# Normalised graph convolution followed by a top-two expert feed-forward layer

A Trainium2 kernel in Tile, and a series of changes to it. Each change is traced through the code, then its result is given.

The kernel normalises and projects the node features, and `parts` splits each scaled result into a high and a low half in `hp2`. The first `NDT` destination tiles are summed densely: `counts` builds an adjacency tile from one-hot matmuls, and `sums` multiplies it into a `ps_o` bank. The last `NGT` tiles are summed from gathered rows: `fetch` loads `rows`, `g_hot` builds one-hots on the scalar engine, and `g_sums` accumulates into the single `ps_g` bank. `node` turns each finished bank into rows of `x1_d` and `stat` collects their statistics, interleaved by the step number `q` in a hand-ordered loop, with tracked tile dependencies supplying the waits. A routing phase then picks two experts, an `otherwise` loop recomputes everything if `g_check` raised `bad_i`, and the last phase runs `layer_1` and `layer_2` over groups of up to four tiles.

## The inputs

The reference program's inputs, by name, type and shape:

~~~text
x: float32 [6250, 256]
src: int32 [206250]
dst: int32 [206250]
L0_gnn_W: float32 [256, 256]
L0_gnn_b: float32 [256]
L0_gnn_prelu_a: float32 [256]
L0_ffn_Wr: float32 [256, 8]
L0_ffn_br: float32 [8]
L0_ffn_W1: float32 [8, 256, 512]
L0_ffn_b1: float32 [8, 512]
L0_ffn_W2: float32 [8, 512, 256]
L0_ffn_b2: float32 [8, 256]
L0_ffn_gamma: float32 [256]
L0_ffn_beta: float32 [256]
~~~

## The kernel

This version passes the check below. Parts that the changes do not touch are left out, as marked.

~~~python
import itertools
import math
from contextlib import ExitStack
import concourse.bass as bass
import concourse.tile as tile
from concourse import mybir
from concourse.bass import ds
from concourse.masks import make_identity
from concourse._compat import with_exitstack
F32 = mybir.dt.float32
BF16 = mybir.dt.bfloat16
F32R = mybir.dt.float32r
F16 = mybir.dt.float16
I32 = mybir.dt.int32
I16 = mybir.dt.int16
AF = mybir.ActivationFunctionType
OP = mybir.AluOpType
AX = mybir.AxisListType
DVE = mybir.EngineType.DVE
SP = mybir.EngineType.SP
ACT = mybir.EngineType.Activation
P = 128
FAR = 16383
LN_EPS = 1e-5
TOP_K = 2
CAPACITY_FACTOR = 1.25
PE = mybir.EngineType.PE
POOL = mybir.EngineType.Pool
# ... lines 29 to 47 left out
):
    nc = tc.nc
    N, D = x.shape
    (E,) = src.shape
    NE, _, FF = w1.shape
    NT = -(-N // P)
    ND = D // P
    NF = FF // P
    NCH = -(-E // P)
    NSB = -(-NCH // P)
    NPAD = NT * P
    NC = -(-NPAD // (2 * P))
    NPR = NC * P
    PK = 2 * NT
    TB = 7
    WP = 5
    WE = 512
    mu = 2.0 * E / N
    spans = [
        (max(0, int(j * mu - 6 * math.sqrt(j * mu))),
         min(WE, P + int(j * mu + 6 * math.sqrt(j * mu)))) for j in range(WP)
    ]
    whole = [(0, WE)] * WP
    assert NT % TB == 0 and D == 2 * P and N % 2 == 0 and PK <= P and E >= WE and NC % WP == 0
    NB_T = NT // TB
    QT = 4
    GC = 36
    GE = GC * P
    NQ = 14
    NGT = (NT - 4) * QT // (NQ + QT)
    NDT = NT - NGT
    G0 = NDT - 1 - -(-NGT * NQ // QT)
    GM = -(-GC // NQ)
    assert E >= GE and NQ > QT and G0 >= 2
    const = ctx.enter_context(tc.tile_pool(name="const", bufs=1))
    big = ctx.enter_context(tc.tile_pool(name="big", bufs=1))
    main = ExitStack()
    wide = main.enter_context(tc.tile_pool(name="wide", bufs=1))
    ap = main.enter_context(tc.tile_pool(name="ap", bufs=1))
    slots = main.enter_context(tc.tile_pool(name="slots", bufs=1))
    op2 = main.enter_context(tc.tile_pool(name="oh", bufs=2))
    dram = ctx.enter_context(tc.tile_pool(name="dram", bufs=1, space=bass.MemoryType.DRAM))
    def rows_of(i):
        return min(P, N - i * P)
    def node_rows(i):
        r = rows_of(i)
        return [(0, i * P, r)] + ([(r, 0, P - r)] if r < P else [])
    def bcast_row(pool, v, name, eng):
        t = pool.tile([P, v.shape[0]], F32, name=name)
        eng.dma_start(out=t, in_=v.partition_broadcast(P))
        return t
    NW = NC // WP
    WA = 3
    HG = 16
    def unit():
        return op2.tile([P, HG * (P + PK) // 2], F32, name="unit")
    assert HG * (P + PK) // 2 >= WP * P * 2
    HK = NT // 2
    assert NT == 2 * HK + 1
    dinv = big.tile([P, NT], F32, name="dinv")
    rs = big.tile([P, NT], F32, name="rs")
    sc = big.tile([P, NT], F32, name="sc")
    bad_i = big.tile([P, 1], I32, name="bad_i")
    mean2 = big.tile([P, NT], F32, name="mean2")
    rstd2 = big.tile([P, NT], F32, name="rstd2")
    hs_d = dram.tile([NPAD, D], F32, name="hs_d")
    hl_d = dram.tile([NPAD, 2 * D], F32, name="hl_d")
    tot = big.tile([P, 4], F32, name="tot")
    g_src = big.tile([P, NGT, GC], I32, name="g_src")
    g_dst = big.tile([P, NGT, GC], I32, name="g_dst")
    g_neg = g_dst.bitcast(F32)
    g_first = big.tile([P, NGT], F32, name="g_first")
    g_at = big.tile([P, NGT], I32, name="g_at")
    x1_d = dram.tile([NPAD, D], F32, name="x1_d")
    hp2 = [None] * NB_T
    pk_d = dram.tile([NSB * P * P, 2], F32, name="pk_d")
    ident_r = const.tile([P, P], F32R, name="ident_r")
    ident = ident_r.bitcast(F32)
    ident_b = const.tile([P, P], BF16, name="ident_b")
    iota_f = const.tile([P, P], F32, name="iota_f")
    ones = const.tile([P, P], F32, name="ones")
    acc = const.tile([P, D], F32, name="acc")
    back = const.tile([P, NE], F32, name="back")
    iota2 = wide.tile([P, P, 2], BF16, name="iota2")
    keyT = wide.tile([P, NPR], BF16, name="keyT")
    loT = wide.tile([P, NPR], BF16, name="loT")
    early = ap.tile([P, NT * P], F32, name="early", tag="a1")
    room = [0]
    def in_early(words, dtype):
        room[0] += words
        return early[:, room[0] - words : room[0]].bitcast(dtype)
    hk = []
    def h_room(i):
        t = ap.tile([P, NT * P], F32, name="hk", tag=f"a{i}")
        hk.append((i * HK, HK, t[:, : HK * D].rearrange("p (t d) -> p t d", d=D)))
    h_room(0)
    hk2 = wide.tile([P, 1, D], F32, name="hk2")
    def h_at(n, m=1):
        i = min(n // HK, 2)
        return hk[i][2][:, n - i * HK : n - i * HK + m, :]
    order = ExitStack()
    order.enter_context(tc.manual_schedule(engines={PE, DVE, ACT, SP, POOL}))
    with ExitStack() as ph:
        ep = ph.enter_context(tc.tile_pool(name="ep", bufs=1))
        wp = ph.enter_context(tc.tile_pool(name="wp", bufs=1))
        xt_ = ph.enter_context(tc.tile_pool(name="xt_", bufs=2))
        ps_t = ph.enter_context(tc.tile_pool(name="ps_t", bufs=2, space=bass.MemoryType.PSUM))
        ps_h = ph.enter_context(tc.tile_pool(name="ps_h", bufs=2, space=bass.MemoryType.PSUM))
        ps_k = ph.enter_context(tc.tile_pool(name="ps_k", bufs=1, space=bass.MemoryType.PSUM))
        ps_c = ph.enter_context(tc.tile_pool(name="ps_c", bufs=1, space=bass.MemoryType.PSUM))
# ... lines 158 to 160 left out
        edges = slots.tile([P, 2, NSB, P], I32, name="edges", tag="s1")
# ... lines 162 to 181 left out
        def x_load(i):
            if i % 2 == 0:
                x_two[0] = slots.tile([P, 2, TB, D], F32, name="xb", tag=f"s{2 + i // 2}")
# ... lines 185 to 195 left out
        w_sb = ep.tile([P, ND, D], F32, name="w_sb")
# ... lines 197 to 201 left out
        NG = NW * P
# ... lines 203 to 206 left out
        mean_m = ep.tile([P, P], F32, name="mean_m")
        nc.vector.memset(mean_m, 1.0 / D)
        ones_b = ep.tile([P, 1], BF16, name="ones_b")
        nc.vector.memset(ones_b, 1.0)
        ident_0 = ep.tile([P, P], F32, name="ident_0")
        make_identity(nc, ident_0)
        q_i = ep.tile([P, NC], I32, name="q_i")
# ... lines 214 to 220 left out
        gi = ep.tile([P, 2 * NGT + 1], I32, name="gi")
# ... lines 222 to 224 left out
        q_f = ep.tile([P, NC], F32, name="q_f")
        nc.vector.tensor_copy(q_f, q_i)
        q_a = ep.tile([P, NC], F32, name="q_a")
        nc.vector.tensor_scalar(q_a, q_f, -1.0, 0.5, op0=OP.mult, op1=OP.add)
        q_n = ep.tile([P, NC], F32, name="q_n")
# ... lines 230 to 233 left out
        g_before = ep.tile([P, NGT], F32, name="g_before")
        nc.vector.tensor_scalar(g_before, gi[:, NGT : 2 * NGT], float(NDT), None, op0=OP.is_lt)
        g_part = ep.tile([P, 1], F32, name="g_part")
# ... lines 237 to 240 left out
        base = ep.tile([P, NW, WP], F32, name="base")
# ... lines 242 to 246 left out
        none = ep.tile([P, NC], F32, name="none")
# ... lines 248 to 251 left out
        pw = ps_h.tile([P, 2, D], F32, name="p")
# ... lines 253 to 257 left out
        pcnt = ps_c.tile([P, P], F32, name="pcnt")
        s_f = ep.tile([P, NSB], F32, name="s_f")
# ... lines 260 to 271 left out
        st_f = ep.tile([P, NW], F32, name="st_f")
        st_i = ep.tile([P, NW], I32, name="st_i")
        st_a = ep.tile([P, NW, WP], F32, name="st_a")
# ... lines 275 to 277 left out
        pk = slots.tile([P, NSB, P, 2], F32, name="pk", tag="s0")
# ... lines 279 to 298 left out
        NH = -(-NT // 2)
        def h_step(m, between):
            if m < NH:
                nt = min(2, NT - 2 * m)
                pt = ps_t.tile([P, 2, ND, P], F32, name="pt")
# ... lines 304 to 309 left out
                xT = xt_.tile([P, 2, ND, P], F32, name="xT")
# ... lines 311 to 313 left out
            if m > 0:
                nt, xT = turned.pop(m - 1)
                p = ps_h.tile([P, 2, D], F32, name="p")
# ... lines 317 to 323 left out
        steps = iter(range(NH + 1))
        def h_some(n, between=lambda: None):
            for m in itertools.islice(steps, n):
                h_step(m, between)
                n -= 1
            return n == 0
        st = ep.tile([P, NT, 6], F32, name="st")
        def x_stats(i):
            for t in range(TB):
                nc.vector.bn_stats(st[:, i * TB + t, :], xbs[i][:, t, :])
        r_f = ep.tile([P, NC], F32, name="r_f")
        r_i = ep.tile([P, NC], I32, name="r_i")
# ... lines 336 to 370 left out
        def one_hots(u):
            if u * HG >= NDT * P // 2:
                return
            s = slice(u * HG, (u + 1) * HG)
            pair = []
            at, room_ = 0, unit().bitcast(BF16)
            for v, m in ((loT, P), (keyT, PK)):
                oh = room_[:, at : at + HG * m].rearrange("p (q m t) -> p q m t", m=m, t=2)
                at += HG * m
                nc.vector.tensor_tensor(
                    oh,
                    iota2[:, :m, :].unsqueeze(1).to_broadcast([P, HG // 2, m, 2]),
                    v[:, s].rearrange("p (q t) -> p q t", t=2).unsqueeze(2)
                    .to_broadcast([P, HG // 2, m, 2]),
                    OP.is_equal,
                )
                pair.append(oh)
            ohs[u] = pair
        ev = slots.tile([P, NPR, 2], BF16, name="ev", tag=f"s{NB_T - 1}")
        kts = {}
        def keys(w):
            key = kts[w] = wp.tile([P, WP, P], BF16, name="key")
            s = slice(w * WP, (w + 1) * WP)
            nc.vector.tensor_tensor(
                key, runs[w][:, :, :, 0], q_n[:, s].unsqueeze(2).to_broadcast([P, WP, P]),
                OP.subtract,
            )
        def turn_keys(w):
# ... lines 399 to 402 left out
            pks = [ps_k.tile([P, WP, P], BF16, name=f"pk{i}") for i in range(2)]
# ... lines 404 to 412 left out
        def key_hots(w):
            s = slice(w * WP, (w + 1) * WP)
            k = keyT.rearrange("s (p c) -> s p c", c=NC)[:, :, s]
            e = ev.rearrange("s (p c) j -> s p c j", c=NC)[:, :, s, :]
            nc.vector.tensor_scalar(e[:, :, :, 0], k, float(NT), None, op0=OP.is_lt)
            nc.vector.scalar_tensor_tensor(
                e[:, :, :, 1], k, float(2 * NT), e[:, :, :, 0], op0=OP.is_lt, op1=OP.subtract
            )
# ... lines 421 to 438 left out
        dm = ep.tile([P, NT], F32, name="dm")
        va = ep.tile([P, NT], F32, name="va")
        for w in range(NW):
# ... lines 442 to 452 left out
            if w + 1 == NW:
                nc.vector.reciprocal(rs, rs)
            h_some(2 if w + 1 < NW else 1)
            key_hots(w)
        pdeg = pcnt[:, NW : NW + NT]
        for n in range(NT):
            nc.tensor.matmul(
# ... lines 460 to 463 left out
        deg = ep.tile([P, NT], F32, name="deg")
        nc.vector.tensor_scalar(deg, pdeg, 1.0, None, op0=OP.add)
        nc.scalar.activation(dinv, deg, AF.Sqrt)
        nc.vector.reciprocal(dinv, dinv)
        nc.vector.tensor_tensor(sc, rs, dinv, OP.mult)
        def parts(n):
            i, t = divmod(n, TB)
            if t == 0:
                hp2[i] = slots.tile([P, TB, 2, D], F32R, name=f"hp{i}", tag=f"s{i}")
            h = h_at(n)[:, 0, :]
            s = sc[:, n : n + 1]
            hi, lo = (hp2[i][:, t, k, :] for k in range(2))
            nc.scalar.activation(hi, h, AF.Copy, scale=s)
            nc.vector.scalar_tensor_tensor(
                lo, h, s, hi.bitcast(F32), op0=OP.mult, op1=OP.subtract
            )
        ns = iter(range(NT))
        def some_parts(k):
            for n in itertools.islice(ns, k):
                parts(n)
# ... lines 484 to 488 left out
        pto = ps_h.tile([P, 2, D], F32, name="p")
        nc.tensor.matmul(pto[:NT, 0, :P], deg, ones, start=True, stop=True)
        tto = ep.tile([P, P], F32, name="tto")
        nc.scalar.copy(tto[:NT], pto[:NT, 0, :P])
        nc.tensor.matmul(pto[:, 1, :NGT], tto[:NT], g_before[:NT], start=True, stop=True)
        g_s = ep.tile([P, NGT], F32, name="g_s")
# ... lines 495 to 499 left out
    with main:
# ... lines 501 to 503 left out
        wr_sb = const.tile([P, ND, NE], F32, name="wr_sb")
        nc.sync.dma_start(out=wr_sb, in_=wr.rearrange("(k p) e -> p k e", p=P))
        np_ = main.enter_context(tc.tile_pool(name="np", bufs=3))
        sp_ = main.enter_context(tc.tile_pool(name="sp", bufs=2))
        gp = main.enter_context(tc.tile_pool(name="gp", bufs=6))
        og = main.enter_context(tc.tile_pool(name="og", bufs=2))
        ps_g = main.enter_context(tc.tile_pool(name="ps_g", bufs=1, space=bass.MemoryType.PSUM))
        ps_a = main.enter_context(tc.tile_pool(name="ps_a", bufs=4, space=bass.MemoryType.PSUM))
        ps_o = main.enter_context(tc.tile_pool(name="ps_o", bufs=3, space=bass.MemoryType.PSUM))
        BG = 4
        NBG = P // 2 // BG
        NHG = P // 2 // HG
        NBH = HG // BG
        tiles, pouts, xs, x1s = {}, {}, {}, {}
        def counts(n, b):
            if n >= NDT:
                return
            if b == 0:
                tiles[n] = ap.tile([P, NT, P], F32R, name="a_t", tag=f"a{n % 2}")
            pa = ps_a.tile([P, BG, 2, NT], F32, name="pa")
            for i in range(BG):
                w = n * (P // 2) + b * BG + i
                oh_lo, oh_key = ohs[w // HG]
                q, t = divmod(w % HG, 2)
                nc.tensor.matmul(
                    pa[:, i].rearrange("p j h -> p (j h)"), oh_lo[:, q, :, t],
                    oh_key[:, q, :, t], start=True, stop=True,
                )
            nc.scalar.copy(
                tiles[n][:, :, b * 2 * BG : (b + 1) * 2 * BG],
                pa.rearrange("p i j h -> p h (i j)"),
            )
        def own(n):
            a = tiles[n][:, n, :]
            nc.vector.tensor_tensor(a, a.bitcast(F32), ident, OP.add)
        def sums(n, h0, h1):
            if h0 == 0:
                pouts[n] = ps_o.tile([P, 2, D], F32, name="po")
            for h in range(h0, h1):
                g = (n + 1 + h) % NT
                nc.tensor.matmul(
                    pouts[n].rearrange("p k d -> p (k d)"), tiles[n][:, g, :],
                    hp2[g // TB][:, g % TB].rearrange("p k d -> p (k d)"),
                    start=(h == 0), stop=(h == NT - 1),
                )
        def load(n, name="xs"):
            xs[n] = np_.tile([P, D], F32, name=name, bufs=3 if name == "xs" else 1)
            for p0, r0, r in node_rows(n):
                nc.sync.dma_start(out=xs[n][p0 : p0 + r, :], in_=x[r0 : r0 + r, :])
        def node(n):
            x1 = sp_.tile([P, D], F32, name="x1")
            x1s[n] = x1
            nc.scalar.copy(x1, pouts[n][:, 0, :])
            nc.vector.tensor_tensor(x1, x1, pouts[n][:, 1, :], OP.add)
            nc.vector.scalar_tensor_tensor(
                x1, x1, dinv[:, n : n + 1], b_bc, op0=OP.mult, op1=OP.add
            )
            low = sp_.tile([P, D], F32, name="low")
            nc.vector.scalar_tensor_tensor(low, x1, 0.0, a_bc, op0=OP.min, op1=OP.mult)
            nc.vector.scalar_tensor_tensor(x1, x1, 0.0, low, op0=OP.max, op1=OP.add)
            nc.vector.tensor_tensor(x1, x1, xs.pop(n), OP.add)
            nc.sync.dma_start(out=x1_d[n * P : (n + 1) * P, :], in_=x1)
        def stat(n):
            x1 = x1s.pop(n)
            st = np_.tile([P, 6], F32, name="st2")
            mv = np_.tile([P, 2], F32, name="mv2")
            nc.vector.bn_stats(st, x1)
            nc.vector.bn_aggr(mv, st)
            r = rows_of(n)
            nc.vector.tensor_copy(mean2[:r, n : n + 1], mv[:r, 0:1])
            rs = rstd2[:, n : n + 1]
            nc.vector.tensor_scalar(rs[:r], mv[:r, 1:2], LN_EPS, None, op0=OP.add)
            nc.scalar.activation(rs[:r], rs[:r], AF.Sqrt)
            nc.vector.reciprocal(rs[:r], rs[:r])
            nc.vector.scalar_tensor_tensor(
                acc[:r], x1[:r], rs[:r], acc[:r], op0=OP.mult, op1=OP.add
            )
        def g_edges(g):
            if g >= NGT:
                return
            for v, t in ((src, g_src), (dst, g_dst)):
                nc.gpsimd.indirect_dma_start(
                    out=t[:, g, :], out_offset=None, in_=v.rearrange("(e o) -> e o", o=1),
                    in_offset=bass.IndirectOffsetOnAxis(ap=g_at[:, g : g + 1], axis=0),
                )
        def g_less(g):
            if g >= NGT:
                return
            nc.vector.scalar_tensor_tensor(
                g_neg[:, g, :], g_dst[:, g, :], -1.0,
                g_first[:, g : g + 1].to_broadcast([P, GC]), op0=OP.mult, op1=OP.add,
            )
        def g_check():
            least = np_.tile([P, 1], F32, name="least", bufs=1)
            nc.vector.tensor_reduce(least, keyT, AX.X, OP.min)
            nc.vector.tensor_scalar(tot[:, 1:2], least, 0.0, None, op0=OP.is_lt)
            some = sp_.tile([P, D], F32, name="low").bitcast(BF16)[:, : NGT * GC]
            flat = g_neg.rearrange("p g c -> p (g c)")
            nc.vector.tensor_scalar(some, flat, 0.5, None, op0=OP.is_lt)
            nc.vector.scalar_tensor_tensor(
                some, flat, 0.5 - P, some, op0=OP.is_gt, op1=OP.mult
            )
            nc.vector.tensor_reduce(tot[:, 2:3], some, AX.X, OP.add)
            nc.vector.tensor_tensor(tot[:, 2:3], tot[:, 3:4], tot[:, 2:3], OP.subtract)
            pt = ps_o.tile([P, 2, D], F32, name="po")[:, 0, :3]
            nc.tensor.matmul(pt, ones, tot[:, :3], start=True, stop=True)
            bad_f = np_.tile([P, 3], F32, name="bad_f", bufs=1)
            nc.vector.tensor_scalar(
                bad_f[:, 0:1], pt[:, 0:1], float(E + NPAD), None, op0=OP.not_equal
            )
            nc.vector.scalar_tensor_tensor(
                bad_f[:, 0:1], pt[:, 1:2], 0.5, bad_f[:, 0:1], op0=OP.is_gt, op1=OP.max
            )
            nc.vector.scalar_tensor_tensor(
                bad_f[:, 0:1], pt[:, 2:3], float(NGT * P), bad_f[:, 0:1],
                op0=OP.not_equal, op1=OP.max,
            )
            nc.vector.tensor_copy(bad_i, bad_f[:, 0:1])
        g_rows, g_hots, g_put = {}, {}, itertools.count()
        def fetch(n):
            for j in itertools.islice(g_put, n):
                if j < NGT * GC:
                    g_rows[j] = gp.tile([P, 2 * D], F32R, name="rows")
                    nc.gpsimd.indirect_dma_start(
                        out=g_rows[j], out_offset=None, in_=hl_d,
                        in_offset=bass.IndirectOffsetOnAxis(
                            ap=g_src[:, j // GC, j % GC : j % GC + 1], axis=0
                        ),
                    )
        def g_chunks(q):
            g, r = divmod(q, NQ)
            return g, range(r * GC // NQ, (r + 1) * GC // NQ) if 0 <= g < NGT else ()
        def g_hot(q):
            g, chunks = g_chunks(q)
            if not chunks:
                return
            oh = g_hots[q] = og.tile([P, GM, P], F32R, name="oh_g")
            for i, c in enumerate(chunks):
                nc.scalar.activation(oh[:, i, :], iota_f, AF.Abs, bias=g_neg[:, g, c : c + 1])
            oh = oh[:, : len(chunks), :]
            nc.scalar.activation(oh, oh.bitcast(F32), AF.Relu, scale=-1.0, bias=1.0)
        def g_sums(q):
            g, chunks = g_chunks(q)
            if not chunks:
                return
            n = NDT + g
            if chunks[0] == 0:
                pouts[n] = ps_g.tile([P, 2, D], F32, name="pg")
                nc.tensor.matmul(
                    pouts[n].rearrange("p k d -> p (k d)"), ident_r,
                    hp2[n // TB][:, n % TB].rearrange("p k d -> p (k d)"),
                    start=True, stop=False,
                )
            oh = g_hots.pop(q)
            for i, c in enumerate(chunks):
                nc.tensor.matmul(
                    pouts[n].rearrange("p k d -> p (k d)"), oh[:, i, :],
                    g_rows.pop(g * GC + c), start=False, stop=(c == GC - 1),
                )
            fetch(len(chunks))
        for n in range(3):
            load(n)
        def keep(i):
            nc.sync.dma_start(
                out=hl_d[i * TB * P : (i + 1) * TB * P, :].rearrange("(t p) d -> p t d", p=P),
                in_=hp2[i].rearrange("p t k d -> p t (k d)").bitcast(F32),
            )
        def counts_of(n, c):
            for b in range(NBH):
                counts(n, c * NBH + b)
# ... lines 674 to 696 left out
        for c in range(NHG):
            counts_of(1, c)
            one_hots(NHG + 2 + c) if c < 3 else None
        for g in range(3):
            g_edges(g)
        assert NHG == QT
        for n in range(1, NDT):
            for c in range(NHG):
                q = (n - G0) * NHG + c
                g_hot(q)
                one_hots((n + 1) * NHG + c + 1)
                for b in range(NBH):
                    counts(n + 1, c * NBH + b)
                sums(n, c * NT // NHG, (c + 1) * NT // NHG)
                done, since = divmod(q, NQ)
                done += NDT - 1
                if since == 0 and NDT <= done < NT:
                    node(done)
                if c == 1 and n > 0:
                    node(n - 1)
                    if n + 2 < NDT:
                        load(n + 2)
                if c == 2:
                    own(n)
                if since == 2 and NDT <= done < NT:
                    stat(done)
                if since == NQ - QT and NDT - 1 <= done < NT - 1:
                    load(done + 1, "xg")
                if c == 3 and n > 0:
                    stat(n - 1)
                g_sums(q)
                if since == 1 and q > 0:
                    g_edges(q // NQ + 3)
                if since == 9 and q > 0:
                    g_less(q // NQ + 3)
            if n == max(G0 - 2, 1):
                for g in range(3):
                    g_less(g)
                fetch(6)
            if n == NDT - 3:
                g_check()
        node(NDT - 1)
        if since < 2:
            stat(done)
        stat(NDT - 1)
        order.close()
    TN = 4
    AH = 3
    rest = NT % TN or TN
    groups = [(0, rest)] + [(t0, TN) for t0 in range(rest, NT, TN)]
    late = ctx.enter_context(tc.tile_pool(name="late", bufs=1))
    hp = ctx.enter_context(tc.tile_pool(name="hp", bufs=2))
    xp = ctx.enter_context(tc.tile_pool(name="xp", bufs=AH + 3))
    w1_sb = late.tile([P, TOP_K, ND, FF], F32, name="w1_sb")
    w2_sb = late.tile([P, TOP_K, NF, D], F32, name="w2_sb")
    b1_sb = late.tile([P, TOP_K, NF], F32, name="b1_sb")
    b2_sb = late.tile([P, D], F32, name="b2_sb")
    b2_t = late.tile([P, TOP_K, D], F32, name="b2_t")
    topw = late.tile([P, TOP_K], F32, name="topw")
    b1_r = late.tile([NE * NF, P], F32, name="b1_r")
    b1T = late.tile([P, NE * NF], F32, name="b1T")
    ahead = {}
    def take(i):
        yt = xp.tile([P, TN, D], F32, name="yt")
        xt = xp.tile([P, TN, D], F32, name="xt")
        xT = hp.tile([P, ND, TN * P], F32, name="xT2", bufs=AH + 1)
        ahead[i] = yt, xT, xt
        fill(i)
    def fill(i):
        t0, nt = groups[i]
        nc.sync.dma_start(
            out=ahead[i][2][:, :nt, :],
            in_=x1_d[t0 * P : (t0 + nt) * P, :].rearrange("(t p) d -> p t d", p=P),
        )
    def turn(i, ps_x, eng):
        t0, nt = groups[i]
        yt, xT, xt = ahead[i]
        px = ps_x.tile([P, ND, TN, P], F32, name="px")
        for t in range(nt):
            n = t0 + t
            eng.tensor_scalar(
                yt[:, t, :], xt[:, t, :], mean2[:, n : n + 1], rstd2[:, n : n + 1],
                op0=OP.subtract, op1=OP.mult,
            )
            for k in range(ND):
                nc.tensor.transpose(px[:, k, t, :], yt[:, t, k * P : (k + 1) * P], ident)
        for k in range(ND):
            nc.scalar.copy(xT[:, k, : nt * P], px[:, k, :nt, :].rearrange("p t e -> p (t e)"))
    def biases(i):
        _, nt = groups[i]
        yt, _, xt = ahead[i]
        nc.gpsimd.tensor_tensor(
            yt[:, :nt, :], yt[:, :nt, :], b2_sb.unsqueeze(1).to_broadcast([P, nt, D]), OP.add
        )
        nc.gpsimd.tensor_tensor(
            xt[:, :nt, :], xt[:, :nt, :], beta_bc.unsqueeze(1).to_broadcast([P, nt, D]), OP.add
        )
    with ExitStack() as ph:
        ph.enter_context(tc.manual_schedule(engines={PE, DVE, ACT, SP, POOL}))
        ps_x = ph.enter_context(tc.tile_pool(name="ps_x", bufs=2, space=bass.MemoryType.PSUM))
# ... lines 797 to 801 left out
        def route(rp, ps_r, beside, turns):
            junk = rp.tile([P, NT], F32, name="junk")
            mrs = rp.tile([P, 1], F32, name="mrs")
# ... lines 805 to 807 left out
            acc_c = rp.tile([P, D], F32, name="acc_c")
            nc.vector.tensor_scalar(acc_c, acc, mrs, None, op0=OP.subtract)
            pm = ps_r.tile([P, ND], F32, name="pm")
# ... lines 811 to 815 left out
            mean_b = rp.tile([P, ND, P], F32, name="mean_b")
            nc.vector.tensor_copy(mean_b, pm.unsqueeze(2).to_broadcast([P, ND, P]))
            plog = ps_r.tile([P, NE], F32, name="plog")
# ... lines 819 to 823 left out
            def col(name):
                return rp.tile([P, 1], F32, name=name)
            def row(name):
                return rp.tile([P, NE], F32, name=name)
            neg, ex, rw, m1, s1 = row("neg"), row("ex"), row("rw"), col("m1"), col("s1")
            nc.vector.scalar_tensor_tensor(
                neg, plog, -1.0 / N, br_bc, op0=OP.mult, op1=OP.subtract
            )
            nc.vector.tensor_reduce(m1, neg, AX.X, OP.min)
            nc.scalar.activation(ex, neg, AF.Exp, bias=m1, scale=-1.0, accum_out=s1)
            capacity = float(math.ceil(N * CAPACITY_FACTOR / NE))
            nc.vector.reciprocal(s1, s1)
            nc.vector.tensor_scalar(rw, ex, s1, capacity / N, op0=OP.mult, op1=OP.min)
            m2, m2n, s2 = col("m2"), col("m2n"), col("s2")
            nc.vector.tensor_reduce(m2, rw, AX.X, OP.max)
            nc.vector.tensor_scalar(m2n, m2, -1.0, None, op0=OP.mult)
            nc.scalar.activation(ex, rw, AF.Exp, bias=m2n, accum_out=s2)
            nc.vector.reciprocal(s2, s2)
            nc.vector.tensor_scalar(rw, ex, s2, None, op0=OP.mult)
            turns()
            topi_i = rp.tile([P, TOP_K], I32, name="topi_i")
            pick = row("pick")
            first = [col("i0"), col("i1")]
            for k in range(TOP_K):
                nc.vector.tensor_reduce(topw[:, k : k + 1], rw, AX.X, OP.max)
                nc.vector.scalar_tensor_tensor(
                    pick, rw, topw[:, k : k + 1], back, op0=OP.is_equal, op1=OP.mult
                )
                nc.vector.tensor_reduce(first[k], pick, AX.X, OP.min)
                nc.vector.tensor_scalar(
                    topi_i[:, k : k + 1], first[k], float(NE), float(NE - 1),
                    op0=OP.add, op1=OP.min,
                )
                if k + 1 < TOP_K:
                    nc.vector.tensor_scalar(
                        pick, back, first[k], -2.0, op0=OP.is_equal, op1=OP.mult
                    )
                    nc.vector.tensor_tensor(rw, rw, pick, OP.add)
            for k, eng, et in ((0, nc.sync, SP), (1, nc.scalar, ACT)):
                e = nc.values_load(
                    topi_i[0:1, k : k + 1], engines=[et], min_val=0, max_val=NE - 1
                )
                eng.dma_start(
# ... lines 867 to 873 left out
                )
            for k in range(TOP_K):
                e = nc.values_load(
                    topi_i[0:1, k : k + 1], engines=[DVE], min_val=0, max_val=NE - 1
                )
                nc.vector.tensor_copy(b1_sb[:, k], b1T[:, ds(e * NF, NF)])
            wn, s3 = col("wn"), col("s3")
            nc.vector.tensor_scalar(wn, topw[:, 0:1], -1.0, None, op0=OP.mult)
            nc.scalar.activation(topw, topw, AF.Exp, bias=wn, accum_out=s3)
            nc.vector.reciprocal(s3, s3)
            nc.vector.tensor_scalar(topw, topw, s3, None, op0=OP.mult)
        def otherwise():
            bad = nc.values_load(bad_i[0:1, 0:1], min_val=0, max_val=1)
            with tc.For_i(0, bad), ExitStack() as ph:
                fp = ph.enter_context(tc.tile_pool(name="fp", bufs=1))
                ps_f = ph.enter_context(tc.tile_pool(name="ps_f", bufs=1, space=bass.MemoryType.PSUM))
                NCF = E // P
                left = E - NCF * P
                NTF = N // P
                deg_f = fp.tile([P, NT], F32, name="deg_f")
                nc.vector.memset(deg_f, 1.0)
                wf = fp.tile([P, ND, D], F32, name="wf")
# ... lines 896 to 898 left out
                total = fp.tile([P, NT, D], F32, name="total")
                def of_chunk(v, c, pad, name):
                    t = fp.tile([P, 1], I32, name=name)
# ... lines 902 to 912 left out
                def degrees(c):
                    d_i = of_chunk(dst, c, FAR, "d_i")
                    h_i = fp.tile([P, 1], I32, name="h_i")
                    nc.vector.tensor_scalar(h_i, d_i, 7, None, op0=OP.arith_shift_right)
                    l_i = fp.tile([P, 1], I32, name="l_i")
                    nc.vector.tensor_scalar(l_i, d_i, P - 1, None, op0=OP.bitwise_and)
                    hl_f = fp.tile([P, 2], F32, name="hl_f")
                    nc.vector.tensor_copy(hl_f[:, 0:1], h_i)
                    nc.vector.tensor_copy(hl_f[:, 1:2], l_i)
                    oh_h = fp.tile([P, NT], F32, name="oh_h")
                    nc.vector.tensor_scalar(oh_h, iota_f[:, :NT], hl_f[:, 0:1], None, op0=OP.is_equal)
                    oh_l = fp.tile([P, P], F32, name="oh_l")
                    nc.vector.tensor_scalar(oh_l, iota_f, hl_f[:, 1:2], None, op0=OP.is_equal)
                    pd = ps_f.tile([P, D], F32, name="pg")[:, :NT]
                    nc.tensor.matmul(pd, oh_l, oh_h, start=True, stop=True)
                    nc.vector.tensor_tensor(deg_f, deg_f, pd, OP.add)
                def tile_of(v, t):
                    if t is None:
                        return v[NTF * P : min(N, v.shape[0]), :]
                    return (
                        v[: NTF * P, :].rearrange("(t p) d -> p t d", p=P)[:, ds(t, 1), :]
                        .rearrange("p o d -> p (o d)")
                    )
                def col(v, t):
                    return v[:, NTF:] if t is None else v[:, ds(t, 1)]
                def layernorm_of(v, mean, rstd):
                    st = fp.tile([P, 6], F32, name="st_o")
                    mv = fp.tile([P, 2], F32, name="mv_o")
                    nc.vector.bn_stats(st, v)
                    nc.vector.bn_aggr(mv, st)
                    nc.vector.tensor_copy(mean, mv[:, 0:1])
                    nc.vector.tensor_scalar(rstd, mv[:, 1:2], LN_EPS, None, op0=OP.add)
                    nc.scalar.activation(rstd, rstd, AF.Sqrt)
                    nc.vector.reciprocal(rstd, rstd)
                def x_of(t):
                    xo = fp.tile([P, D], F32, name="xo")
                    if t is None:
                        nc.vector.memset(xo, 0.0)
                        nc.sync.dma_start(out=xo[: N - NTF * P, :], in_=tile_of(x, t))
                    else:
                        nc.sync.dma_start(out=xo, in_=tile_of(x, t))
                    return xo
                def scaled_h(t):
                    xo = x_of(t)
                    mo = fp.tile([P, 1], F32, name="mo")
                    ro = fp.tile([P, 1], F32, name="ro")
                    layernorm_of(xo, mo, ro)
                    nc.vector.tensor_scalar(xo, xo, mo, ro, op0=OP.subtract, op1=OP.mult)
                    pt = ps_f.tile([P, ND, P], F32, name="pt_o")
                    for k in range(ND):
                        nc.tensor.transpose(pt[:, k, :], xo[:, k * P : (k + 1) * P], ident)
                    xT = fp.tile([P, ND, P], F32, name="xT_o")
                    nc.vector.tensor_copy(xT, pt)
                    ph_ = ps_f.tile([P, D], F32, name="pg")
# ... lines 967 to 970 left out
                    ho = fp.tile([P, D], F32, name="ho")
# ... lines 972 to 980 left out
                def messages(c):
                    s_i2 = of_chunk(src, c, 0, "s_i2")
                    d_i2 = of_chunk(dst, c, FAR, "d_i2")
                    g_f = fp.tile([P, D], F32, name="g_f")
# ... lines 985 to 988 left out
                    d_f = fp.tile([P, 1], F32, name="d_f")
                    nc.vector.tensor_copy(d_f, d_i2)
                    with tc.For_i(0, NT) as t:
                        oh_d = fp.tile([P, P], F32, name="oh_d")
                        nc.vector.tensor_scalar(oh_d, iota_f, d_f, None, op0=OP.is_equal)
                        nc.vector.tensor_scalar(d_f, d_f, float(P), None, op0=OP.subtract)
                        pg = ps_f.tile([P, D], F32, name="pg")
# ... lines 996 to 998 left out
                def first_out(t):
# ... lines 1000 to 1003 left out
                    vo = fp.tile([P, D], F32, name="vo")
# ... lines 1005 to 1007 left out
                    lo = fp.tile([P, D], F32, name="lo_o")
# ... lines 1009 to 1011 left out
                    mo = fp.tile([P, 1], F32, name="mo2")
                    ro = fp.tile([P, 1], F32, name="ro2")
# ... lines 1014 to 1022 left out
                    else:
                        nc.sync.dma_start(out=tile_of(x1_d, t), in_=vo)
                def over(n, some, rest_):
                    with tc.For_i(0, n) as i:
                        some(i)
                    if rest_:
                        some(None)
                over(NCF, degrees, left)
                nc.scalar.activation(deg_f, deg_f, AF.Sqrt)
                nc.vector.reciprocal(dinv, deg_f)
                over(NTF, scaled_h, NTF < NT)
                over(NCF, messages, left)
                nc.vector.memset(acc, 0.0)
                over(NTF, first_out, NTF < NT)
                route(fp, ps_f, lambda: None, lambda: None)
                for i in range(AH):
                    fill(i)
                    turn(i, ps_x, nc.vector)
        with ExitStack() as once:
            rp = once.enter_context(tc.tile_pool(name="rp", bufs=1))
            ps_r = once.enter_context(
                tc.tile_pool(name="ps_r", bufs=1, space=bass.MemoryType.PSUM)
            )
            dry = rp.tile([P, 1], F32, name="dry")
            nc.scalar.activation(dry, ones[:, 0:1], AF.Exp)
            def beside():
                pb1 = ps_r.tile([P, NE * NF], F32, name="pb1")
                nc.tensor.transpose(pb1, b1_r, ident[: NE * NF, : NE * NF])
                nc.scalar.copy(b1T, pb1)
            def turns():
                for i in range(AH - 1):
                    turn(i, ps_x, nc.gpsimd)
            route(rp, ps_r, beside, turns)
            turn(AH - 1, ps_x, nc.gpsimd)
        otherwise()
        for k in range(TOP_K):
            wk = topw[:, k : k + 1]
            if k == 0:
                nc.vector.tensor_scalar(b2_sb, b2_t[:, k], wk, None, op0=OP.mult)
            else:
                nc.vector.scalar_tensor_tensor(
                    b2_sb, b2_t[:, k], wk, b2_sb, op0=OP.mult, op1=OP.add
                )
        for k in range(TOP_K):
            nc.vector.tensor_scalar(
                w2_sb[:, k], w2_sb[:, k], topw[:, k : k + 1], None, op0=OP.mult
            )
        for i in range(AH):
            biases(i)
    with ExitStack() as ph:
        op_ = ph.enter_context(tc.tile_pool(name="op", bufs=3))
        ps_x = ph.enter_context(tc.tile_pool(name="ps_y", bufs=1, space=bass.MemoryType.PSUM))
        ps_1 = ph.enter_context(tc.tile_pool(name="ps_1", bufs=3, space=bass.MemoryType.PSUM))
        ps_2 = ph.enter_context(tc.tile_pool(name="ps_2", bufs=3, space=bass.MemoryType.PSUM))
        hTs = {}
        def layer_1(i):
            t0, nt = groups[i]
            cols = min(nt * P, N - t0 * P)
            xT = ahead[i][1]
            hT = hTs[i] = hp.tile([P, TOP_K, NF, TN * P], F32, name="hT")
            for e in range(TOP_K):
                for f in range(NF):
                    p1 = ps_1.tile([P, TN * P], F32, name="p1")
                    for k in range(ND):
                        nc.tensor.matmul(
                            p1[:, :cols], w1_sb[:, e, k, f * P : (f + 1) * P],
                            xT[:, k, :cols], start=(k == 0), stop=(k == ND - 1),
                        )
                    nc.scalar.activation(
                        hT[:, e, f, :cols], p1[:, :cols], AF.Gelu, bias=b1_sb[:, e, f : f + 1]
                    )
        def layer_2(i):
            t0, nt = groups[i]
            yt, _, xt = ahead.pop(i)
            hT = hTs.pop(i)
            st = op_.tile([P, TN, 6], F32, name="st3")
            mv = op_.tile([P, TN, 2], F32, name="mv3")
            rs = op_.tile([P, TN], F32, name="rs3")
            for t in range(nt):
                n = t0 + t
                r = rows_of(n)
                p2 = ps_2.tile([P, D], F32, name="p2")
                for e in range(TOP_K):
                    for f in range(NF):
                        nc.tensor.matmul(
                            p2[:r], hT[:, e, f, t * P : t * P + r], w2_sb[:, e, f, :],
                            start=(e == 0 and f == 0), stop=(e == TOP_K - 1 and f == NF - 1),
                        )
                y = yt[:r, t, :]
                nc.vector.tensor_tensor(y, y, p2[:r], OP.add)
                nc.vector.bn_stats(st[:r, t, :], y)
                nc.vector.bn_aggr(mv[:r, t, :], st[:r, t, :])
                rt = rs[:r, t : t + 1]
                nc.vector.tensor_scalar(rt, mv[:r, t, 1:2], LN_EPS, None, op0=OP.add)
                nc.scalar.activation(rt, rt, AF.Sqrt)
                nc.vector.scalar_tensor_tensor(
                    y, y, mv[:r, t, 0:1], gamma_bc[:r], op0=OP.subtract, op1=OP.mult
                )
                nc.vector.reciprocal(rt, rt)
                nc.vector.scalar_tensor_tensor(
                    y, y, rt, xt[:r, t, :], op0=OP.mult, op1=OP.add
                )
                nc.sync.dma_start(out=out[n * P : n * P + r, :], in_=y)
        layer_1(0)
        for i in range(len(groups)):
            if i + 1 < len(groups):
                layer_1(i + 1)
            if i + AH < len(groups):
                take(i + AH)
                turn(i + AH, ps_x, nc.vector)
                biases(i + AH)
            layer_2(i)
_INS = [
# ... lines 1136 to 1138 left out
def kernel(**inputs):
    import numpy as _np
    import concourse.bacc as _bacc
    import concourse.tile as _tile
    from concourse import mybir as _mybir
    from concourse.bass_utils import run_bass_kernel_spmd as _run
    nc = _bacc.Bacc("TRN2", target_bir_lowering=False, num_devices=1)
    arrays, args = {}, []
    for name in _INS:
        a = _np.ascontiguousarray(inputs[name])
        arrays[f"in_{name}_dram"] = a
        args.append(
            nc.dram_tensor(
# ... lines 1152 to 1155 left out
    args.append(
        nc.dram_tensor("out_0_dram", x.shape, _mybir.dt.from_np(x.dtype), kind="ExternalOutput").ap()
# ... lines 1158 to 1163 left out
~~~

## The check

Each version is built for the chip and then run in the instruction-level simulator with its race detector on. The run must end, and the outputs must be finite and agree with the reference within bounds. A version can fail by a data race (a PSUM bank conflict among them), a semaphore race, a deadlock, NaN or inf, wrong values, a read of memory that it has not written, or a refusal by the build. The simulator fills memory that was never written with NaN and refuses most reads of bytes that still belong to an earlier tile. Tile gives a tile its slot at its first write; tiles of one tag take their slots in the order in which the code first writes them, while other ready work may be reordered; a deadlock over slots is found when the kernel is built.

## Change 1, to the kernel above

~~~diff
--- before.py
+++ after.py
@@ -553,11 +553,10 @@
         def node(n):
             x1 = sp_.tile([P, D], F32, name="x1")
             x1s[n] = x1
-            nc.scalar.copy(x1, pouts[n][:, 0, :])
-            nc.vector.tensor_tensor(x1, x1, pouts[n][:, 1, :], OP.add)
-            nc.vector.scalar_tensor_tensor(
-                x1, x1, dinv[:, n : n + 1], b_bc, op0=OP.mult, op1=OP.add
-            )
+            for k, add in ((0, b_bc), (1, x1)):
+                nc.vector.scalar_tensor_tensor(
+                    x1, pouts[n][:, k, :], dinv[:, n : n + 1], add, op0=OP.mult, op1=OP.add
+                )
             low = sp_.tile([P, D], F32, name="low")
             nc.vector.scalar_tensor_tensor(low, x1, 0.0, a_bc, op0=OP.min, op1=OP.mult)
             nc.vector.scalar_tensor_tensor(x1, x1, 0.0, low, op0=OP.max, op1=OP.add)
~~~

This change replaces the scalar copy, add and scaling at the head of `node` with two vector instructions that each scale one half of `pouts[n]` by `dinv` and add `b_bc`, then `x1`. Two things are to be checked: whether each instruction takes at most one tensor input from PSUM, and whether the two passes through `x1` give both halves scaled once with `b_bc` added once.

Each `scalar_tensor_tensor` names `pouts[n][:, k, :]` as its one PSUM tensor. The other tensor is `b_bc` for `k` = 0 and `x1` for `k` = 1, both in SBUF, and `dinv[:, n : n + 1]` is a one-column pointer scalar. The Trainium skill's page "PSUM — Partial Sum Buffer" says that a second PSUM tensor input reads as zeros, and that pointer scalars do not count. One PSUM tensor per instruction keeps both reads real.

`parts` stores `hi` as `h * s` and `lo` as `h * s - hi`, and `sums` multiplies both in one matmul of 512 columns, so half 0 and half 1 of the bank are the two parts of one sum. The first pass writes `x1 = p0 * dinv + b_bc`. The second writes `x1 = p1 * dinv + x1`, element for element in place, and the tracked write of `x1` makes it wait for the first. The total is `(p0 + p1) * dinv + b_bc`: each half is scaled once and the bias enters once. Both reads belong to the bank's accessors, so its slot is released only after them.

Verdict: it passes the check.

Result: the version passed the check.

## Change 2, on top of change 1

~~~diff
--- before.py
+++ after.py
@@ -734,6 +734,8 @@
                 fetch(6)
             if n == NDT - 3:
                 g_check()
+            if n == NDT - 2:
+                bad = nc.values_load(bad_i[0:1, 0:1], min_val=0, max_val=1)
         node(NDT - 1)
         if since < 2:
             stat(done)
@@ -745,20 +747,21 @@
     groups = [(0, rest)] + [(t0, TN) for t0 in range(rest, NT, TN)]
     late = ctx.enter_context(tc.tile_pool(name="late", bufs=1))
     hp = ctx.enter_context(tc.tile_pool(name="hp", bufs=2))
-    xp = ctx.enter_context(tc.tile_pool(name="xp", bufs=AH + 3))
+    xp = ctx.enter_context(tc.tile_pool(name="xp", bufs=AH + 4))
     w1_sb = late.tile([P, TOP_K, ND, FF], F32, name="w1_sb")
     w2_sb = late.tile([P, TOP_K, NF, D], F32, name="w2_sb")
     b1_sb = late.tile([P, TOP_K, NF], F32, name="b1_sb")
     b2_sb = late.tile([P, D], F32, name="b2_sb")
     b2_t = late.tile([P, TOP_K, D], F32, name="b2_t")
     topw = late.tile([P, TOP_K], F32, name="topw")
+    topi_i = late.tile([P, TOP_K], I32, name="topi_i")
     b1_r = late.tile([NE * NF, P], F32, name="b1_r")
     b1T = late.tile([P, NE * NF], F32, name="b1T")
     ahead = {}
     def take(i):
         yt = xp.tile([P, TN, D], F32, name="yt")
         xt = xp.tile([P, TN, D], F32, name="xt")
-        xT = hp.tile([P, ND, TN * P], F32, name="xT2", bufs=AH + 1)
+        xT = hp.tile([P, ND, TN * P], F32, name="xT2", bufs=AH + 2)
         ahead[i] = yt, xT, xt
         fill(i)
     def fill(i):
@@ -840,7 +843,6 @@
             nc.vector.reciprocal(s2, s2)
             nc.vector.tensor_scalar(rw, ex, s2, None, op0=OP.mult)
             turns()
-            topi_i = rp.tile([P, TOP_K], I32, name="topi_i")
             pick = row("pick")
             first = [col("i0"), col("i1")]
             for k in range(TOP_K):
@@ -858,6 +860,7 @@
                         pick, back, first[k], -2.0, op0=OP.is_equal, op1=OP.mult
                     )
                     nc.vector.tensor_tensor(rw, rw, pick, OP.add)
+        def weights(col):
             for k, eng, et in ((0, nc.sync, SP), (1, nc.scalar, ACT)):
                 e = nc.values_load(
                     topi_i[0:1, k : k + 1], engines=[et], min_val=0, max_val=NE - 1
@@ -882,7 +885,6 @@
             nc.vector.reciprocal(s3, s3)
             nc.vector.tensor_scalar(topw, topw, s3, None, op0=OP.mult)
         def otherwise():
-            bad = nc.values_load(bad_i[0:1, 0:1], min_val=0, max_val=1)
             with tc.For_i(0, bad), ExitStack() as ph:
                 fp = ph.enter_context(tc.tile_pool(name="fp", bufs=1))
                 ps_f = ph.enter_context(tc.tile_pool(name="ps_f", bufs=1, space=bass.MemoryType.PSUM))
@@ -1036,14 +1038,15 @@
                 route(fp, ps_f, lambda: None, lambda: None)
                 for i in range(AH):
                     fill(i)
-                    turn(i, ps_x, nc.vector)
+                    if i < AH - 1:
+                        turn(i, ps_x, nc.vector)
         with ExitStack() as once:
             rp = once.enter_context(tc.tile_pool(name="rp", bufs=1))
             ps_r = once.enter_context(
                 tc.tile_pool(name="ps_r", bufs=1, space=bass.MemoryType.PSUM)
             )
             dry = rp.tile([P, 1], F32, name="dry")
-            nc.scalar.activation(dry, ones[:, 0:1], AF.Exp)
+            nc.scalar.activation(dry, rstd2[:, NDT - 1 : NDT], AF.Exp, scale=0.0)
             def beside():
                 pb1 = ps_r.tile([P, NE * NF], F32, name="pb1")
                 nc.tensor.transpose(pb1, b1_r, ident[: NE * NF, : NE * NF])
@@ -1052,8 +1055,11 @@
                 for i in range(AH - 1):
                     turn(i, ps_x, nc.gpsimd)
             route(rp, ps_r, beside, turns)
+        otherwise()
+        with ExitStack() as once:
+            wp = once.enter_context(tc.tile_pool(name="wp", bufs=1))
+            weights(lambda name: wp.tile([P, 1], F32, name=name))
             turn(AH - 1, ps_x, nc.gpsimd)
-        otherwise()
         for k in range(TOP_K):
             wk = topw[:, k : k + 1]
             if k == 0:
@@ -1069,6 +1075,7 @@
         for i in range(AH):
             biases(i)
     with ExitStack() as ph:
+        ph.enter_context(tc.manual_schedule(engines={PE, DVE, ACT, SP, POOL}))
         op_ = ph.enter_context(tc.tile_pool(name="op", bufs=3))
         ps_x = ph.enter_context(tc.tile_pool(name="ps_y", bufs=1, space=bass.MemoryType.PSUM))
         ps_1 = ph.enter_context(tc.tile_pool(name="ps_1", bufs=3, space=bass.MemoryType.PSUM))
@@ -1122,14 +1129,16 @@
                     y, y, rt, xt[:r, t, :], op0=OP.mult, op1=OP.add
                 )
                 nc.sync.dma_start(out=out[n * P : n * P + r, :], in_=y)
+        take(AH)
         layer_1(0)
         for i in range(len(groups)):
             if i + 1 < len(groups):
                 layer_1(i + 1)
             if i + AH < len(groups):
-                take(i + AH)
                 turn(i + AH, ps_x, nc.vector)
                 biases(i + AH)
+            if i + AH + 1 < len(groups):
+                take(i + AH + 1)
             layer_2(i)
 _INS = [
     "x", "src", "dst", "L0_gnn_W", "L0_gnn_b", "L0_gnn_prelu_a", "L0_ffn_Wr", "L0_ffn_br",
~~~

This change loads `bad` inside the tile loop, moves `weights` and the last early `turn` behind `otherwise`, and issues the final phase in manual order with `take` one group earlier. Two things are to be checked: whether `bad` is read after `g_check` writes `bad_i` and holds until `tc.For_i(0, bad)`, and whether every `take` and `turn` gets its slots without waiting on later-issued instructions.

The asserts leave `NT` = 49, hence `NGT` = 10 and `NDT` = 39. `g_check` is issued at `n` = 36 and ends with `nc.vector.tensor_copy(bad_i, bad_f[:, 0:1])`. The load stands at the end of `n` = 37, inside `range(1, 39)`, and reads that tile, so the tracked write orders it. `values_load` returns a value, and `otherwise` takes that same `bad` for `tc.For_i(0, bad)`. Expert indices survive in `topi_i`, now a `late` tile, until `weights` reads them after the fallback.

There are 13 groups. Iteration `i` issues `layer_1(i + 1)`, `turn(i + 3)`, `biases(i + 3)`, `take(i + 4)` and `layer_2(i)`. With seven `xt` slots, `take(i + 4)` needs group `i - 3`, finished by an earlier `layer_2`. `yt` is first written in `turn(i + 3)` and needs group `i - 4`. With five `xT2` slots that turn needs group `i - 2`, last read by `layer_1(i - 2)`. `hT` of `i + 1` needs `layer_2(i - 1)`, and `px` needs the previous turn's copies. Each wait points to earlier code, and each `turn` follows its `take`.

Verdict: it passes the check.

Result: the version passed the check.

## Change 3, on top of change 1

~~~diff
--- before.py
+++ after.py
@@ -76,7 +76,7 @@
     NQ = 14
     NGT = (NT - 4) * QT // (NQ + QT)
     NDT = NT - NGT
-    G0 = NDT - 1 - -(-NGT * NQ // QT)
+    G0 = NDT - -(-NGT * NQ // QT)
     GM = -(-GC // NQ)
     assert E >= GE and NQ > QT and G0 >= 2
     const = ctx.enter_context(tc.tile_pool(name="const", bufs=1))
@@ -734,6 +734,8 @@
                 fetch(6)
             if n == NDT - 3:
                 g_check()
+            if n == NDT - 2:
+                bad = nc.values_load(bad_i[0:1, 0:1], min_val=0, max_val=1)
         node(NDT - 1)
         if since < 2:
             stat(done)
~~~

This change starts the gathered tiles one iteration later by raising `G0` by one, and adds a load of `bad` at `n == NDT - 2`. Two things are to be checked: whether `q` still reaches `NGT * NQ` within the loop so that `node` and `stat` run for tile `NT - 1`, and whether `bad_i` is fully written by `g_check` before the added `values_load` reads it.

`NT % TB == 0`, odd `NT`, `PK <= P` and `NC % WP == 0` leave `NT` = 49, so `NGT` = 10, `NDT` = 39, and `G0` becomes 39 - 35 = 4. The loop ends at `n` = 38, `c` = 3, where `q` = 34 * 4 + 3 = 139. `NGT * NQ` is 140. `g_sums(139)` closes the sum of tile 48, but `node(48)` needs `since == 0` with `done` = 48, which is `q` = 140. After the loop `since` is 13, so `if since < 2:` does nothing, and only tile 38 is handled there. `node(48)` and `stat(48)` are never issued.

The added load is sound: `g_check` writes `bad_i` at `n` = 36, the load follows at `n` = 37, and `otherwise` still loads its own copy.

`groups` ends with `(45, 4)`. Its `fill` reads 512 rows of `x1_d`, of which the last 128 belong to tile 48. With `bad` zero the fallback rewrites nothing, so these rows hold the NaN of unwritten memory. The missing `stat(48)` also leaves `acc` one tile short, but that sum stays finite; the NaN is met at the `x1_d` read.

Verdict: it produces NaN or inf.

Result: the version produced NaN or inf.

~~~text
NonfiniteError: x1_d_88 has 32768 nan elements, 25%
~~~
